# A change to a kernel

A Trainium2 kernel in Tile. Each change is traced through the code before it is run; then its result is given, and at the end why.

## The inputs

From the reference program:

~~~python
kernel_name = 'mk_conv_seq_d4_conv_nhwc256_5b2b37'
~~~

The reference program's inputs, by name, type and shape:

~~~text
x: float32 [4, 64, 256, 256]
L0_conv_z: float32 [1, 256, 33]
L0_conv_Xw1: float32 [33, 64]
L0_conv_Xb1: float32 [64]
L0_conv_Xw2: float32 [64, 64]
L0_conv_Xb2: float32 [64]
L0_conv_Xw3: float32 [64, 64]
L0_conv_Xb3: float32 [64]
L0_conv_Xwo: float32 [64, 64]
L0_conv_Xfreq: float32 [1, 64]
L0_conv_Yw1: float32 [33, 64]
L0_conv_Yb1: float32 [64]
L0_conv_Yw2: float32 [64, 64]
L0_conv_Yb2: float32 [64]
L0_conv_Yw3: float32 [64, 64]
L0_conv_Yb3: float32 [64]
L0_conv_Ywo: float32 [64, 64]
L0_conv_Yfreq: float32 [1, 64]
L0_conv_bias: float32 [64]
L1_conv_v: float32 [2, 1, 1, 256, 256]
L1_conv_conv_w: float32 [2, 64, 64]
L1_conv_tau: float32 [2, 1, 1, 256, 256]
L2_conv_z: float32 [1, 256, 33]
L2_conv_Xw1: float32 [33, 64]
L2_conv_Xb1: float32 [64]
L2_conv_Xw2: float32 [64, 64]
L2_conv_Xb2: float32 [64]
L2_conv_Xw3: float32 [64, 64]
L2_conv_Xb3: float32 [64]
L2_conv_Xwo: float32 [64, 64]
L2_conv_Xfreq: float32 [1, 64]
L2_conv_Yw1: float32 [33, 64]
L2_conv_Yb1: float32 [64]
L2_conv_Yw2: float32 [64, 64]
L2_conv_Yb2: float32 [64]
L2_conv_Yw3: float32 [64, 64]
L2_conv_Yb3: float32 [64]
L2_conv_Ywo: float32 [64, 64]
L2_conv_Yfreq: float32 [1, 64]
L2_conv_bias: float32 [64]
L3_conv_z: float32 [1, 256, 33]
L3_conv_Xw1: float32 [33, 64]
L3_conv_Xb1: float32 [64]
L3_conv_Xw2: float32 [64, 64]
L3_conv_Xb2: float32 [64]
L3_conv_Xw3: float32 [64, 64]
L3_conv_Xb3: float32 [64]
L3_conv_Xwo: float32 [64, 64]
L3_conv_Xfreq: float32 [1, 64]
L3_conv_Yw1: float32 [33, 64]
L3_conv_Yb1: float32 [64]
L3_conv_Yw2: float32 [64, 64]
L3_conv_Yb2: float32 [64]
L3_conv_Yw3: float32 [64, 64]
L3_conv_Yb3: float32 [64]
L3_conv_Ywo: float32 [64, 64]
L3_conv_Yfreq: float32 [1, 64]
L3_conv_bias: float32 [64]
~~~

## The kernel

This version passes the check below. Parts that the changes do not touch are left out, as marked.

~~~python
import math
from contextlib import ExitStack
import numpy as np
import concourse.bass as bass
import concourse.tile as tile
from concourse import mybir
from concourse._compat import with_exitstack
F32 = mybir.dt.float32
AF = mybir.ActivationFunctionType
ALU = mybir.AluOpType
PSUM = bass.MemoryType.PSUM
DRAM = bass.MemoryType.DRAM
P = 128
B, C, N = 4, 64, 256
ROW = 64
BLOCKS = N // ROW
HALF = N // 2
EMB, ORDER = 33, 64
CONV = ("L0_conv_", "L2_conv_", "L3_conv_")
NL = len(CONV)
PERIOD = N + ROW
ITEMS = 3
SPAN = ITEMS * PERIOD
REPEATS = 20
COPIES = 2 * REPEATS * ITEMS
FIRST = 4
GROUPS = 2
NB = B // GROUPS
CI = 4 // NB
M = CI * NB
ROUNDS = C // CI
HALVES = 2 * ROUNDS
STEPS = C
FULL = 2
A_PIECES = 2 * BLOCKS + 2
C_PIECES = 4 * BLOCKS + 2
AHEAD = 3
SHRINK = (1, 2, 3, 5, 6, 10, 11, 12, 14, 15)
W = 2 * N
PAIR = 2 * 2 * ROUNDS * NB * W + NB * W
IMAGES = (GROUPS, NB, ROUNDS, CI, BLOCKS, ROW, N)
TO_ROUNDS = (0, 2, 1, 5, 3, 4, 6)
INV_2PI = float(np.float32(1.0 / (2.0 * math.pi)))
ROUND = 12582912.0
C1 = 6.28125
C2 = float(np.float32(round((2.0 * math.pi - C1) * 2**21) / 2**21))
C3 = float(np.float32(2.0 * math.pi - C1 - C2))
PI = float(np.nextafter(np.float32(math.pi), np.float32(0.0)))
@with_exitstack
def conv_haar_kernel(
    ctx: ExitStack, tc: tile.TileContext, x, zT, w1, wbd, cols, wo, decay, wo_first, decay_first, bias, forward, inverse, wrow, pack, v, v_rows, out
):
    nc = tc.nc
    ctx.enter_context(tc.manual_schedule())
    const = ctx.enter_context(tc.tile_pool(name="const", bufs=1))
    dram = ctx.enter_context(tc.tile_pool(name="dram", bufs=1, space=DRAM))
    def coefficients(name):
        return dram.tile([CI, STEPS // 2, PAIR], F32, tag=name, name=name)
    coef = [coefficients(f"coef{g}") for g in range(GROUPS)]
    mixed = [coefficients(f"mixed{g}") for g in range(GROUPS)]
    unshrunk = coefficients("unshrunk")
    filt = [dram.tile([ROUNDS, 2, REPEATS, ITEMS, PERIOD], F32, tag=f"filt{l}", name=f"filt{l}") for l in range(NL)]
    def pool(name, bufs, stack=ctx, **kw):
        return stack.enter_context(tc.tile_pool(name=name, bufs=bufs, reuse_waits="tile", **kw))
    ac = pool("ac", 2)
    acps = pool("acps", 4, space=PSUM)
    def big(tag, name, bufs):
        return ac.tile([P, 2 * M, N], F32, tag=tag, name=name, bufs=bufs)
    def blocks(images):
        return images.rearrange("p (i k) j -> p i k j", i=2)
    rings = [acps]
    asked = [0]
    def banks(name):
        ring = rings[asked[0] % len(rings)]
        asked[0] += 1
        return [ring.tile([P, 2, N], F32, tag="ps", name=f"{name}_{r}") for r in range(2)]
    def load_x(t):
        grp, r = divmod(t, ROUNDS)
        xs = big("in", f"x_{t}", 3)
        n = CI if grp == 0 else 2 * M
        for k in range(0, 2 * M, n):
            nc.sync.dma_start(xs[:, k : k + n], x[grp, r, :, k : k + n])
        return xs
    def load_toeplitz(l, t):
        both = ac.tile([P, SPAN - ROW], F32, tag="toep", name=f"toep{l}_{t}", bufs=4)
        for r in range(2):
            start = filt[l].offset + (t % ROUNDS * 2 + r) * REPEATS * SPAN
            src = bass.AP(filt[l].tensor, start, [[SPAN - 4, 16], [SPAN - 1, 4], [1, SPAN - ROW]])
            nc.sync.dma_start(both[r * ROW : (r + 1) * ROW], src)
        return both
    early = ctx.enter_context(ExitStack())
    mp = early.enter_context(tc.tile_pool(name="mlp", bufs=1))
    mps = early.enter_context(tc.tile_pool(name="mlp_ps", bufs=2, space=PSUM))
    rings += [acps, pool("wide", 2, early, space=PSUM)]
    def constant(name, src, shape):
        t = mp.tile(shape, F32, tag=name, name=f"{name}_sb")
        nc.sync.dma_start(t, src)
        return t
    z_sb = constant("z", zT, [EMB, NL, N])
    w1_sb = constant("w1", w1, [EMB, NL, P])
    cols_sb = constant("cols", cols, [P, NL, 4])
    wbd_sb = [constant("wbd0", wbd[:, 0], [P, 2, P])]
# ... lines 103 to 106 left out
    def network(ls):
        n = len(ls)
        st = {}
        def part(name, width=N, bufs=1):
            return mp.tile([P, n, width], F32, tag=f"{name}{n}", name=f"{name}{ls[0]}", bufs=bufs)
        def product(d):
            ps = st["ps"] = mps.tile([P, n, N], F32, tag="ps", name=f"mlp_ps{ls[0]}{d}")
            for e, l in enumerate(ls):
                if d == 0:
                    nc.tensor.matmul(ps[:, e, :], w1_sb[:, l, :], z_sb[:, l, :], start=True, stop=True)
                else:
                    nc.tensor.matmul(ps[:, e, :], wbd_sb[l][:, d - 1, :], st["h"][:, e, :], start=True, stop=True)
        def shift(d):
            u, k, ps = part("u"), part("k"), st["ps"]
            for e, l in enumerate(ls):
                nc.vector.tensor_scalar(
                    u[:, e, :], ps[:, e, :], cols_sb[:, l, d : d + 1], cols_sb[:, l, 3:4], ALU.add, ALU.mult
                )
            st["u"], st["k"] = u, k
        def reduce(step):
            u, k = st["u"], st["k"]
            if step == 0:
                nc.vector.tensor_scalar(k, u, INV_2PI, ROUND, ALU.mult, ALU.add)
            elif step == 1:
                nc.vector.tensor_scalar(k, k, ROUND, None, ALU.subtract)
            elif step < 5:
                nc.vector.scalar_tensor_tensor(u, k, -(C1, C2, C3)[step - 2], u, ALU.mult, ALU.add)
            else:
                nc.vector.tensor_scalar(u, u, PI, -PI, ALU.min, ALU.max)
        def sine():
            st["h"] = part("h", bufs=2)
            nc.scalar.activation(st["h"], st["u"], AF.Sin)
        def repeated(r):
            ps = mps.tile([COPIES, N], F32, tag="ps", name=f"mlp_first{r}")
            nc.tensor.matmul(ps, wo_first_sb[:, r], st["h"][:, 0], start=True, stop=True)
            t = repeats[r]
            nc.vector.tensor_tensor(t[:, :N], ps, decay_first_sb[:, r], ALU.mult)
            nc.sync.dma_start(filt[0][r].rearrange("h c k e -> (h c k) e"), t)
        def last(e, k):
            l = ls[e]
            if k == 0:
                filters[l] = mp.tile([HALVES, ITEMS, PERIOD], F32, tag=f"padded{l}", name=f"padded{l}")
                nc.vector.memset(filters[l], 0.0)
            ps = st[l, k] = mps.tile([HALVES, N], F32, tag="ps", name=f"mlp_out{l}_{k}")
            nc.tensor.matmul(ps, wo_sb[:, l, k], st["h"][:, e, :], start=True, stop=True)
        def decayed(e, k):
            l = ls[e]
            nc.vector.tensor_tensor(filters[l][:, k, :N], st[l, k], decay_sb[:, k], ALU.mult)
        pieces = []
        for d in range(3):
            pieces += [lambda d=d: product(d), lambda d=d: shift(d), *(lambda k=k: reduce(k) for k in range(6)), sine]
        if ls == [0]:
            pieces += [lambda r=r: repeated(r) for r in range(2)]
            pieces += [lambda r=r: first_toep.append(load_toeplitz(0, r)) for r in range(2)]
            pieces += [lambda r=r: repeated(r) for r in range(2, FIRST)]
        ends = [(f, e, k) for e in range(n) for k in range(ITEMS) for f in (last, decayed)]
        return pieces + [lambda f=f, e=e, k=k: f(e, k) for f, e, k in ends]
    filters = {}
    first_toep = []
    repeats = [mp.tile([COPIES, PERIOD], F32, tag=f"first{r}", name=f"first{r}") for r in range(FIRST)]
    for t in repeats:
        nc.gpsimd.memset(t, 0.0)
    def spread(l, begin, end, parts):
        def put(copies):
            at = slice(2 * begin, 2 * end)
            src = filters[l][at].rearrange("p k e -> p (k e)").unsqueeze(1)
            to = filt[l].rearrange("t h c k e -> (t h) c (k e)")[at, copies]
            nc.sync.dma_start(to, src.to_broadcast([2 * (end - begin), copies.stop - copies.start, SPAN]))
        n = REPEATS // parts
        return [lambda c=c: put(slice(c * n, (c + 1) * n)) for c in range(parts)]
    first_x = [load_x(0)]
    forward_sb = const.tile([P, ROW], F32, tag="forward", name="forward_sb")
    nc.sync.dma_start(forward_sb, forward)
    inverse_sb = const.tile([P, ROW], F32, tag="inverse", name="inverse_sb")
    nc.sync.dma_start(inverse_sb, inverse)
    wrow_sb = const.tile([P, N], F32, tag="wrow", name="wrow_sb")
    nc.sync.dma_start(wrow_sb, wrow.partition_broadcast(P))
    bias_sb = const.tile([P, NL * C], F32, tag="bias", name="bias_sb")
    nc.sync.dma_start(bias_sb, bias.partition_broadcast(P))
    for p in network([0]):
        p()
    rest = []
    rest.append(lambda: wbd_sb.extend(constant(f"wbd{l}", wbd[:, l], [P, 2, P]) for l in (1, 2)))
    rest += network([1, 2])
    rest += spread(1, 0, ROUNDS, 10) + spread(2, 0, ROUNDS, 10)
    TILES = [(r, c) for r in range(2) for c in range(2)]
    def half(r):
        return slice(r * ROW, (r + 1) * ROW)
    def toeplitz(ps, data, t, j):
        for k in range(BLOCKS):
            for r, c in TILES:
                nc.tensor.matmul(
                    ps[r][half(c), j % 2, k * ROW :],
                    data[half(r), c, k, bass.ts(j, ROW)],
                    t(r, c)[:, : N - k * ROW],
                    start=k == 0,
                    stop=k == BLOCKS - 1,
                    tile_position=(r * ROW, c * ROW),
                )
    def haar(ps, pairs, matrix):
        for r, c in TILES:
            nc.tensor.matmul(
                ps[r][half(c)].rearrange("p h k -> p (h k)"),
                matrix[half(r)],
                pairs(r, c).rearrange("p h k -> p (h k)"),
                start=True,
                stop=True,
                tile_position=(r * ROW, c * ROW),
            )
    def filters_x(toep):
        return lambda r, c: toep[half(r), c * PERIOD : c * PERIOD + N]
    def filters_y(toep):
        return lambda r, c: toep[half(r), CI * PERIOD :]
    def forward_free(src, dst, name):
        cur, half = src, HALF
        whole = dst.rearrange("p n (k q) -> p n k q", k=BLOCKS)
        to = dst.rearrange("p n (k q) -> p (n k) q", k=BLOCKS)
        while half > 0:
            sums = nxt = None
            if half > 1:
                nxt = ac.tile([P, 2 * M, half], F32, tag=f"h{half}", name=f"{name}{half}", bufs=1)
# ... lines 228 to 244 left out
            half //= 2
    def diffs(src, half):
        if half < BLOCKS:
            return src.rearrange("p n (k q) -> p n k q", k=BLOCKS)[:, :, half : 2 * half, 0]
        m = half // BLOCKS
        return src.rearrange("p n (k q) -> p (n k) q", k=BLOCKS)[:, :, m : 2 * m]
    def scales(src):
        half = 2
        while half < N:
# ... lines 254 to 256 left out
    def inverse_free(src, dst, name, engine):
        blocks = src.rearrange("p n (k q) -> p n k q", k=BLOCKS)
        cur, half = blocks[:, :, 0:1, 0], 1
        while half < N:
            o = dst
            if half < HALF:
                o = ac.tile([P, 2 * M, 2 * half], F32, tag=f"h{2 * half}", name=f"{name}{2 * half}", bufs=1)
# ... lines 264 to 278 left out
    waiting = []
    def later(op):
        waiting.append(op)
    def flush():
        ops = list(waiting)
        waiting.clear()
        for op in ops:
            op()
    def run(ops, count):
        for _ in range(count):
            next(ops, None)
    def all_rows(grp_tile, r, images, joined):
        parts = images.rearrange("(m q) (h n) k -> q m h (n k)", q=2, h=2)
        n = NB * W
        pairs = []
        for q in range(2):
            for h in (slice(0, 2),) if joined else (slice(0, 1), slice(1, 2)):
                at = grp_tile.offset + ((h.start * 2 + q) * ROUNDS + r) * n
                rows = [[PAIR, P // 2], [2 * ROUNDS * n, h.stop - h.start], [1, n]]
                pairs.append((bass.AP(grp_tile.tensor, at, rows), parts[q][:, h]))
        return pairs
    def phase_a():
        total = GROUPS * ROUNDS
        st = [dict() for _ in range(total)]
        def filters(t):
            if t < total:
                st[t]["toep"] = first_toep[t] if t < len(first_toep) else load_toeplitz(0, t)
        def load(t):
            if t < total:
                st[t]["x"] = first_x[t] if t < len(first_x) else load_x(t)
        def rows(t, j):
            s = st[t]
            if j == 0:
                s["y"] = big("t0", f"ay_{t}", 2)
            if j % 2 == 0:
                s["ps"] = banks(f"a1ps{j}_{t}")
            toeplitz(s["ps"], blocks(s["x"]), filters_x(s["toep"]), j)
            if j % 2:
                for r, ps in enumerate(s["ps"]):
                    y = blocks(s["y"])[:, r, j - 1 : j + 1]
                    later(lambda y=y, ps=ps: nc.scalar.copy(y, ps))
        def columns(t, j):
            s = st[t]
            if j == 0:
                s["x1"] = big("m0", f"x1_{t}", 2)
            if j % 2 == 0:
                s["ps2"] = banks(f"a2ps{j}_{t}")
            toeplitz(s["ps2"], blocks(s["y"]), filters_y(s["toep"]), j)
            if j % 2:
                for e, ps in enumerate(s["ps2"]):
                    later(lambda e=e, ps=ps: residual(t, e, j, ps))
            if j == BLOCKS - 1:
                s["fw"] = big("m1", f"fw_{t}", 2)
                s["ops"] = forward_free(s["x1"], s["fw"], f"f{t}_")
        def residual(t, e, j, ps):
# ... lines 334 to 336 left out
            nc.vector.scalar_tensor_tensor(to, old, bias_sb[:, c : c + 1], ps, ALU.mult, ALU.add)
        def product(t, bp):
            s = st[t]
            if bp == 0:
                s["f"] = big("out", f"f_{t}", 2)
            two = banks(f"a3ps{bp}_{t}")
            fw = blocks(s["fw"])
            haar(two, lambda r, c: fw[half(r), c, 2 * bp : 2 * bp + 2], forward_sb)
            for b, ps in enumerate(two):
                f = s["f"][:, 4 * bp + 2 * b : 4 * bp + 2 * b + 2]
                w = wrow_sb.unsqueeze(1).to_broadcast([P, 2, N])
                later(lambda f=f, ps=ps, w=w: nc.vector.tensor_tensor(f, ps, w, ALU.mult))
        def store(t):
            for to, f in all_rows(coef[t // ROUNDS], t % ROUNDS, st[t]["f"], t >= ROUNDS):
                nc.sync.dma_start(to, f)
            st[t].clear()
        middle = BLOCKS + 2
        def piece(t, j):
            flush()
            if t == 0 and j == 0:
                filters(0)
                filters(1)
                load(0)
                load(1)
            if t == 0 and j < BLOCKS:
                copies[j]()
            if j == 2:
                filters(t + 2)
            if j < middle and 1 < t:
                run(st[t - 2]["ops"], 3 if j < BLOCKS else 2)
            if j < BLOCKS:
                if t < total:
                    rows(t, j)
            elif j < middle:
                if 2 < t:
                    product(t - 3, j - BLOCKS)
            elif 0 < t <= total:
                columns(t - 1, j - middle)
            if j == middle + 1 and t > 2:
                store(t - 3)
            if j == A_PIECES - 1:
                load(t + 2)
        copies = spread(0, FIRST, ROUNDS, BLOCKS)
        pieces = [lambda t=t, j=j: piece(t, j) for t in range(total) for j in range(A_PIECES)]
        last = [lambda: [piece(total, j) for j in range(BLOCKS + 1)]]
        last += [lambda j=j: piece(total, j) for j in range(BLOCKS + 1, A_PIECES)]
        last += [lambda bp=bp: (flush(), product(total - 2, bp)) for bp in range(2)]
        t = total - 1
        end = [lambda: (flush(), run(st[t]["ops"], 16), store(t - 1))]
        end += [lambda bp=bp: (flush(), product(t, bp)) for bp in range(2)]
        end.append(lambda: (flush(), store(t)))
        return pieces, last, end
    def phase_b(grp):
        units = 2 * STEPS
        mixers = []
        def raw(u):
            return grp == GROUPS - 1 and u % 2 == 1 and FULL <= u // 2 < STEPS
        st = [dict() for _ in range(STEPS)]
        un = [dict() for _ in range(units)]
        pieces = []
        def step_of(ap, s, images):
            n = NB * W
            at = ap.offset + s // 2 * PAIR + s % 2 * P // CI * n
            rows = bass.AP(ap.tensor, at, [[n, P // CI], [STEPS // 2 * PAIR, CI], [1, n]])
            return rows, images.rearrange("p b w -> p (b w)")
        def load_f(s):
            if s >= STEPS:
                return
            d = st[s]
            d["f"] = bp.tile([P, NB, W], F32, tag="ft", name=f"ft_{grp}_{s}", bufs=4)
            rows, f = step_of(coef[grp], s, d["f"])
            nc.sync.dma_start(f, rows)
        def load_v(s):
# ... lines 410 to 413 left out
            def fetch(first, count, tag):
                n = 2 * count * W
                t = bp.tile([P, count, 2, W], F32, tag=tag, name=f"{tag}_{grp}_{first}_{s}", bufs=3)
                at = v.offset + s * P * 4 * W + first * 2 * W
                nc.sync.dma_start(t.rearrange("p i k w -> p (i k w)"), bass.AP(v.tensor, at, [[4 * W, P], [1, n]]))
                d["v"] += [t[:, i, 0] for i in range(count)]
                d["tau"] += [t[:, i, 1] for i in range(count)]
            fetch(0, 2 if grp < GROUPS - 1 else 1, "v")
            if grp == GROUPS - 1 and not raw(2 * s + 1):
                fetch(1, 1, "raw")
        def four(name, at, b):
            tiles = [st[s][name] for s in range(2)]
            tiles.append(bp.tile([P, NB, W], F32, tag="m", name=f"spare_{name}_{grp}_{b}", bufs=3))
            return [t[at, b, bass.ts(h, N)] for t in tiles for h in range(2)]
        def join(image):
            a, b, c, d, t, u = four("f", half(image), image)
            op = nc.vector.tensor_tensor
            op(t, a, b, ALU.add)
            op(b, a, b, ALU.subtract)
            op(u, c, d, ALU.add)
# ... lines 434 to 438 left out
        def part():
# ... lines 440 to 447 left out
            op(d, b, d, ALU.subtract)
            op(b, t, u, ALU.subtract)
        def mix(u):
            s, i = divmod(u, 2)
            un[u]["f4"] = bps.tile([P, NB, W], F32, tag="f4", name=f"f4_{grp}_{u}", bufs=1)
            for b in range(NB):
                for r in range(2):
                    q = r ^ b
                    nc.tensor.matmul(
                        un[u]["f4"][half(q), b, :],
                        mixers[0][half(r), bass.ts(i, C)],
                        st[s]["f"][half(r), b],
                        start=True,
                        stop=True,
                        tile_position=(r * ROW, q * ROW),
                    )
        def both(u, name):
            return st[u // 2][name][u % 2].unsqueeze(1).to_broadcast([P, NB, W])
        def multiply(u):
            if raw(u):
                t = st[u // 2]["raw"] = bp.tile([P, NB, W], F32, tag="raw", name=f"raw_{grp}_{u}", bufs=3)
                nc.vector.tensor_copy(t, un[u]["f4"])
                return
            un[u]["x"] = bp.tile([P, NB, W], F32, tag="x", name=f"x_{grp}_{u}", bufs=2)
            nc.vector.tensor_tensor(un[u]["x"], un[u]["f4"], both(u, "v"), ALU.mult)
        def sign(u):
            if raw(u):
                return
            un[u]["m"] = bp.tile([P, NB, W], F32, tag="m", name=f"m_{grp}_{u}", bufs=3)
            nc.scalar.activation(un[u]["m"], un[u]["x"], AF.Sign)
        def magnitude(u):
            if raw(u):
                return
            un[u]["a"] = bps.tile([P, NB, W], F32, tag="a", name=f"a_{grp}_{u}", bufs=1)
            nc.scalar.activation(un[u]["a"], un[u]["x"], AF.Abs)
        def less(u):
            if raw(u):
                return
            nc.vector.tensor_tensor(un[u]["a"], un[u]["a"], both(u, "tau"), ALU.subtract)
        def threshold(u):
            if raw(u):
                return
            nc.vector.scalar_tensor_tensor(un[u]["m"], un[u]["a"], 0.0, un[u]["m"], ALU.max, ALU.mult)
        def exchange(s):
            st[s]["other"] = bp.tile([P, W], F32, tag="other", name=f"other_{grp}_{s}", bufs=2)
            for q in range(2):
                nc.scalar.copy(st[s]["other"][half(q)], st[s]["f"][half(1 - q), 1])
        def add(u):
            s, i = divmod(u, 2)
            if raw(u):
                un[u].clear()
                return
            m = un[u]["m"]
            if i:
                nc.gpsimd.tensor_tensor(st[s]["g"], st[s]["g"], m, ALU.add)
            else:
                g = st[s]["g"] = bp.tile([P, NB, W], F32, tag="gt", name=f"gt_{grp}_{s}", bufs=3)
                nc.gpsimd.tensor_tensor(g[:, 0], m[:, 0], st[s]["f"][:, 0], ALU.add)
                nc.gpsimd.tensor_tensor(g[:, 1], m[:, 1], st[s]["other"], ALU.add)
            un[u].clear()
        def store(s):
            to, g = step_of(mixed[grp], s, st[s]["g"])
            nc.sync.dma_start(to, g)
            st[s].clear()
        def store_raw(s):
            if s < FULL:
                t = st[s]["raw"] = bp.tile([P, NB, W], F32, tag="raw", name=f"none_{grp}_{s}", bufs=3)
                nc.gpsimd.memset(t, 0.0)
            to, g = step_of(unshrunk, s, st[s]["raw"])
            nc.sync.dma_start(to, g)
        def piece(u, j):
            s, i = divmod(u, 2)
            if j == 0:
                if u < units:
                    multiply(u)
                if 0 < u <= units:
                    less(u - 1)
                if 1 < u <= units + 1:
                    add(u - 2)
                if i == 0 and s == 3:
                    part()
                    store(0)
                    store(1)
                if i == 0 and s > 3 and not raw(2 * s - 3):
                    store(s - 2)
                if i and raw(2 * s - 1):
                    store(s - 1)
            elif j == 1:
                if u + 1 < units:
                    mix(u + 1)
                if u < units:
                    sign(u)
                if i and s < STEPS and grp == GROUPS - 1:
                    store_raw(s)
                if 0 < u <= units:
                    threshold(u - 1)
                if i == 0 and s > 0:
                    load_v(s + 2)
                    load_f(s + 3)
            else:
                if u < units:
                    magnitude(u)
                if i == 0 and s < STEPS:
                    exchange(s)
        def start():
            mixers.append(bp.tile([P, P], F32, tag="mix", name=f"mix_{grp}", bufs=1))
            nc.sync.dma_start(mixers[0], pack)
            for s in range(4):
                load_f(s)
            for s in range(3):
                load_v(s)
        pieces += [start] + [lambda: None] * 10 + [lambda: [join(b) for b in range(NB)], lambda: mix(0)]
        for u in range(units + 2):
            for j in range(3):
                pieces.append(lambda u=u, j=j: piece(u, j))
        pieces.append(lambda: piece(units + 2, 0))
        return pieces
    def phase_c():
        total = GROUPS * ROUNDS
        alone = total - ROUNDS
        st = [dict() for _ in range(total)]
        def load(t):
            if t >= total:
                return
            st[t]["g"] = big("in", f"g_{t}", 3)
            st[t]["scales"] = scales(st[t]["g"])
            for rows, g in all_rows(mixed[t // ROUNDS], t % ROUNDS, st[t]["g"], False):
                nc.sync.dma_start(g, rows)
        def load_raw(t):
            if alone <= t < total:
                r = st[t]["raw"] = late["sb"].tile([P, 2 * M, N], F32, tag="raw", name=f"raw_{t}", bufs=2)
                for rows, to in all_rows(unshrunk, t % ROUNDS, r, False):
                    nc.sync.dma_start(to, rows)
        def load_rows():
            late["rows"] = late["sb"].tile([P, 2, 2, W], F32, tag="rows", name="rows")
# ... lines 583 to 588 left out
        def shrink(t, k):
# ... lines 590 to 592 left out
            def split(name, h):
                return s[name].rearrange("p (s b h) k -> p s b (h k)", s=2, b=NB)[:, h]
            def rows(k, h):
                return late["rows"][:, k, h].unsqueeze(1).to_broadcast([P, NB, W])
            h, op = divmod(SHRINK.index(k), 5) if k in SHRINK else (0, -1)
            if op == 0:
                if h == 0:
                    s["shrunk"] = late["sb"].tile([P, 2 * M, N], F32, tag="shrunk", name=f"shrunk_{t}", bufs=2)
                s["x"] = late["ps"].tile([P, NB, W], F32, tag="x", name=f"x_{t}_{h}")
# ... lines 602 to 611 left out
        def scaled(t, count):
            if count and 1 < t < total:
                run(st[t]["scales"], count)
        def filters(t, l):
            if t < total:
                st[t]["toep", l] = load_toeplitz(l, t)
# ... lines 618 to 626 left out
        def step(t, count):
            if t < total:
                run(st[t]["ops"], count)
        def product(t, h):
            if t >= total:
                return
            s = st[t]
            if h == 0:
                s["y"] = big("m1", f"z_{t}", 2)
            two = banks(f"c0ps{h}_{t}")
            ci = s["ci"].rearrange("p (s b h) k -> p s b h k", s=2, b=2)
            haar(two, lambda r, c: ci[half(r), h, c], inverse_sb)
            for e, ps in enumerate(two):
                z = blocks(s["y"])[:, e, 2 * h : 2 * h + 2]
                copy = nc.vector.tensor_copy if e and t >= alone else nc.scalar.copy
                later(lambda z=z, ps=ps, copy=copy: copy(z, ps))
        def rows(t, l, j):
            s = st[t]
            if j == 0:
                s["half", l] = big("t0", f"ch{l}_{t}", 2)
            if j % 2 == 0:
                s["ps", l] = banks(f"c{l}r{j}_{t}")
            toeplitz(s["ps", l], blocks(s["y"]), filters_x(s["toep", l]), j)
            if j % 2:
                for r, ps in enumerate(s["ps", l]):
                    y = blocks(s["half", l])[:, r, j - 1 : j + 1]
                    later(lambda y=y, ps=ps: nc.scalar.copy(y, ps))
        def columns(t, l, j):
            s = st[t]
            if j == 0:
                s["new"] = big("out", f"o_{t}", 2) if l == 2 else big("m0", f"cy_{t}", 2)
            if j % 2 == 0:
                s["ps", l] = banks(f"c{l}c{j}_{t}")
            toeplitz(s["ps", l], blocks(s["half", l]), filters_y(s["toep", l]), j)
            if j % 2:
                new, old = blocks(s["new"]), blocks(s["y"])
                for e, ps in enumerate(s["ps", l]):
                    later(lambda e=e, ps=ps: residual(t, l, e, j, new, old, ps))
            if j == BLOCKS - 1:
                s["y"] = s["new"]
        def residual(t, l, e, j, new, old, ps):
# ... lines 668 to 670 left out
            if l == 2 and t == total - 1:
                nc.sync.dma_start(blocks(out[t // ROUNDS, t % ROUNDS])[:, e, j - 1 : j + 1], to)
        def store(t):
            if t < total - 1:
                n = 2 * CI if t < alone else CI
                for k in range(0, 2 * M, n):
                    nc.sync.dma_start(out[t // ROUNDS, t % ROUNDS][:, k : k + n], st[t]["y"][:, k : k + n])
            st[t].clear()
        R1, C2, R2, C1 = 0, BLOCKS + 1, 2 * BLOCKS + 1, 3 * BLOCKS + 2
        def piece(t, j):
            flush()
            if j == 0:
                if t == 0:
                    load(2)
                sums(t + 2)
            if j == (BLOCKS if t == 0 else 1):
                load(t + 3)
            if j == 2:
                filters(t + 1, 1)
            if j == C2 + BLOCKS + 1 and t > 1:
                store(t - 2)
            if j == R2 + BLOCKS:
                filters(t, 2)
            first = t == alone - AHEAD
            if t >= alone - AHEAD:
                if j == 0 and first:
                    load_raw(alone)
                    load_rows()
                if j == 2 and first:
                    scale_rows()
                if j == BLOCKS + 1:
                    load_raw(t + AHEAD + 1)
                shrink(t + AHEAD, j - 2 * first)
            if R1 <= j < R1 + BLOCKS:
                if t < total:
                    rows(t, 1, j - R1)
            elif C2 <= j < C2 + BLOCKS:
                if 1 < t:
                    columns(t - 2, 2, j - C2)
            elif R2 <= j < R2 + BLOCKS:
                if 0 < t <= total:
                    rows(t - 1, 2, j - R2)
            elif j >= C1:
                if t < total:
                    columns(t, 1, j - C1)
            else:
                product(t + 1, int(j > BLOCKS))
            if t == 0:
                scaled(3, 2 * (2 * BLOCKS <= j < C1))
                scaled(2, int(j > 0))
            else:
                scaled(t + 3, {8: 3, 9: 2, 15: 1, 16: 1}.get(j, 0))
            if j > 0:
                step(t + 2, 1)
        def start():
            load(0)
            load(1)
            filters(0, 1)
            sums(0)
            sums(1)
        before = [start] + [lambda t=t: step(t, 4) for t in range(2) for _ in range(4)]
        haar_first = [lambda h=h: (flush(), product(0, h)) for h in range(2)]
        pieces = [lambda t=t, j=j: piece(t, j) for t in range(total + 2) for j in range(C_PIECES)]
        pieces.append(lambda: (flush(), store(total - 1)))
        return before, haar_first, pieces
    def beside(main, side, lead, tail, weights=(1,)):
        weights = [weights[k % len(weights)] for k in range(len(main))]
        all_of = sum(weights[lead : len(main) - tail])
        done = 0
        for k, p in enumerate(main):
            p()
            want = len(side) * sum(weights[lead : k + 1]) // max(1, all_of)
            for q in side[done:want]:
                q()
            done = max(done, want)
    late = {}
    (a, a_last, a_end), (c_before, c_first, c) = phase_a(), phase_c()
    cut_a, cut_c = (ROUNDS + 2) * A_PIECES + BLOCKS + 4, (ROUNDS - AHEAD) * C_PIECES
    beside(a[:cut_a], rest, 2, 3 * A_PIECES)
    early.close()
    rings[:] = [acps]
    during = ctx.enter_context(ExitStack())
    bp = pool("b", 2, during)
    bps = pool("bps", 2, during, space=PSUM)
    beside(a[cut_a : -2 * A_PIECES], phase_b(0), 2, 0)
    a, head = a[-2 * A_PIECES :], A_PIECES + BLOCKS
    beside(a[:head], c_before[:1], A_PIECES - 1, 0)
    beside(a[head:], c_before[1:5], 0, 2)
    beside(a_last, c_before[5:], 0, 5)
    during.close()
    bp = pool("b2", 2, during)
    bps = pool("bps2", 2, during, space=PSUM)
    mid = 3 * BLOCKS + 2
    main = c_first + a_end[:1] + c[:BLOCKS] + c[mid:C_PIECES] + a_end[1:] + c[BLOCKS:mid] + c[C_PIECES:cut_c]
    beside(main, phase_b(1), len(c_first) + len(a_end) + 2 * BLOCKS, 0)
    during.close()
    rings[:] = [acps, acps, pool("wide2", 2, space=PSUM)]
    late["sb"] = pool("late", 1)
    late["ps"] = pool("late_ps", 1, space=PSUM)
    beside(c[cut_c:], [], 0, 0)
def _haar(n):
    m = np.eye(n)
# ... lines 773 to 780 left out
    at = np.zeros((BLOCKS, ROW), np.int64)
    for k in range(BLOCKS):
        at[k, 0] = k
# ... lines 784 to 787 left out
def _decay():
    t = np.linspace(0.0, 1.0, N, dtype=np.float32)[None, :]
    deltas = np.linspace(math.log(0.01) / 1.5, math.log(0.01) / 0.3, C, dtype=np.float32)[:, None]
    d = np.exp(-t * np.abs(deltas)).astype(np.float32)
    return np.concatenate([d, d / np.float32(2 * N)], axis=0)
def _blocks(a, b):
    m = np.zeros((2 * ORDER, 2 * ORDER), np.float32)
    m[:ORDER, :ORDER] = a
    m[ORDER:, ORDER:] = b
    return m
def kernel(**inputs):
# ... lines 799 to 807 left out
    def by_block(name):
        return ordered(name)[1].reshape(BLOCKS, ROW, N).transpose(1, 0, 2).reshape(ROW, BLOCKS * N)
    def by_row(name):
        m = ordered(name)
        m = m.reshape(2, 2, 2, ROW // 2, 2, N).transpose(3, 1, 4, 0, 2, 5)
        return m.reshape(STEPS, 2, 2, W)
    signs = np.sign(full)[order][:ROW, :ROW]
    signs[0] = 1.0
    scaled = signs * w[order][:ROW, None] / math.sqrt(N)
    signs = signs * w[order][:ROW, None]
    pack = a["L1_conv_conv_w"].transpose(2, 0, 1).reshape(C, P)
    v = np.stack([by_row("v"), by_row("tau")], axis=3)
    filters = [[[r * CI, r * CI + 1, C + r * CI + h] for h in range(2)] for r in range(ROUNDS)]
    filters = np.array(filters).reshape(HALVES, ITEMS)
    first = np.repeat(filters.reshape(ROUNDS, 2, 1, ITEMS)[:FIRST], REPEATS, axis=2).reshape(FIRST, COPIES)
    wo = [_blocks(a[p + "Xwo"], a[p + "Ywo"]) for p in CONV]
    arrays = {
        "x": f(a["x"].reshape(IMAGES).transpose(TO_ROUNDS).reshape(GROUPS, ROUNDS, P, CI * BLOCKS, N)),
        "zT": f(np.stack([a[p + "z"].reshape(N, EMB).T for p in CONV], axis=1)),
        "w1": f(np.stack([np.concatenate([a[p + "Xw1"], a[p + "Yw1"]], axis=1) for p in CONV], axis=1)),
        "wbd": f(
            np.stack(
                [np.stack([_blocks(a[p + "X" + w], a[p + "Y" + w]) for w in ("w2", "w3")], axis=1) for p in CONV],
                axis=1,
            )
        ),
        "cols": f(
            np.stack(
# ... lines 836 to 841 left out
                ],
                axis=1,
            )
        ),
        "wo": f(np.stack([w[:, filters.T] for w in wo], axis=1)),
        "decay": f(_decay()[filters]),
        "wo_first": f(np.stack([wo[0][:, c] for c in first], axis=1)),
        "decay_first": f(np.stack([_decay()[c] for c in first], axis=1)),
        "bias": f(np.concatenate([a[p + "bias"] for p in CONV])),
        "forward": f(np.concatenate([signs.T, signs.T[:, np.arange(ROW) ^ 1]]).astype(np.float32)),
        "inverse": f(np.concatenate([scaled] * 2).astype(np.float32)),
        "wrow": f(w[order].astype(np.float32)),
        "pack": f(np.concatenate([pack, pack])),
        "v": f(np.repeat(v[:, :, None], C, axis=2)),
        "v_rows": f(np.stack([by_block("v"), by_block("tau")], axis=1)),
    }
    nc = bacc.Bacc("TRN2", target_bir_lowering=False, num_devices=1)
    args = [
        nc.dram_tensor(f"in_{n}", m.shape, mybir.dt.from_np(m.dtype), kind="ExternalInput").ap()
        for n, m in arrays.items()
    ]
    args.append(nc.dram_tensor("out", arrays["x"].shape, F32, kind="ExternalOutput").ap())
# ... lines 864 to 869 left out
~~~

## The check

Each version is built for the chip and then run in the instruction-level simulator with its race detector on. The run must end, and the outputs must be finite and agree with the reference within bounds. A version can fail by a data race, a semaphore race, a deadlock, NaN or inf, wrong values, a read of memory that it has not written, or a refusal by the build. The simulator fills memory that was never written with NaN and refuses most reads of bytes that still belong to an earlier tile. Tile gives a tile its slot at its first write; tiles of one tag take their slots in the order in which the code first writes them, while other ready work may be reordered; a deadlock over slots is found when the kernel is built.

## Change 1, to the kernel above

~~~diff
--- before.py
+++ after.py
@@ -48,7 +48,7 @@
 PI = float(np.nextafter(np.float32(math.pi), np.float32(0.0)))
 @with_exitstack
 def conv_haar_kernel(
-    ctx: ExitStack, tc: tile.TileContext, x, zT, w1, wbd, cols, wo, decay, wo_first, decay_first, bias, forward, inverse, wrow, pack, v, v_rows, out
+    ctx: ExitStack, tc: tile.TileContext, x, zT, w1, wbd, cols, wo, decay, wo_first, decay_first, bias, bias_pairs, forward, folds, inverse, wrow, pack, v, v_rows, out
 ):
     nc = tc.nc
     ctx.enter_context(tc.manual_schedule())
@@ -77,7 +77,7 @@
     def load_x(t):
         grp, r = divmod(t, ROUNDS)
         xs = big("in", f"x_{t}", 3)
-        n = CI if grp == 0 else 2 * M
+        n = CI if grp == 0 else M
         for k in range(0, 2 * M, n):
             nc.sync.dma_start(xs[:, k : k + n], x[grp, r, :, k : k + n])
         return xs
@@ -88,6 +88,15 @@
             src = bass.AP(filt[l].tensor, start, [[SPAN - 4, 16], [SPAN - 1, 4], [1, SPAN - ROW]])
             nc.sync.dma_start(both[r * ROW : (r + 1) * ROW], src)
         return both
+    def load_hankel(t):
+        rows = ac.tile([P, SPAN - ROW], F32, tag="toep", name=f"hankel_{t}", bufs=4)
+        for r in range(2):
+            start = filt[0].offset + (t % ROUNDS * 2 + r) * REPEATS * SPAN + PERIOD - ROW + 1
+            src = bass.AP(filt[0].tensor, start, [[SPAN + 4, 16], [SPAN + 1, 4], [1, PERIOD + N]])
+            nc.sync.dma_start(rows[half(r), : PERIOD + N], src)
+        return rows
+    middle = ctx.enter_context(ExitStack())
+    fp = pool("fold", 1, middle)
     early = ctx.enter_context(ExitStack())
     mp = early.enter_context(tc.tile_pool(name="mlp", bufs=1))
     mps = early.enter_context(tc.tile_pool(name="mlp_ps", bufs=2, space=PSUM))
@@ -183,9 +192,14 @@
     nc.sync.dma_start(wrow_sb, wrow.partition_broadcast(P))
     bias_sb = const.tile([P, NL * C], F32, tag="bias", name="bias_sb")
     nc.sync.dma_start(bias_sb, bias.partition_broadcast(P))
+    folds_sb = fp.tile([P, 2, 2, ROW], F32, tag="folds", name="folds_sb")
+    pairs_sb = fp.tile([P, ROUNDS], F32, tag="pairs", name="pairs_sb")
     for p in network([0]):
         p()
-    rest = []
+    def load_folds():
+        nc.sync.dma_start(folds_sb, folds)
+        nc.sync.dma_start(pairs_sb, bias_pairs)
+    rest = [load_folds]
     rest.append(lambda: wbd_sb.extend(constant(f"wbd{l}", wbd[:, l], [P, 2, P]) for l in (1, 2)))
     rest += network([1, 2])
     rest += spread(1, 0, ROUNDS, 10) + spread(2, 0, ROUNDS, 10)
@@ -203,10 +217,10 @@
                     stop=k == BLOCKS - 1,
                     tile_position=(r * ROW, c * ROW),
                 )
-    def haar(ps, pairs, matrix):
+    def haar(ps, pairs, matrix, crossed=False):
         for r, c in TILES:
             nc.tensor.matmul(
-                ps[r][half(c)].rearrange("p h k -> p (h k)"),
+                ps[r ^ c if crossed else r][half(c)].rearrange("p h k -> p (h k)"),
                 matrix[half(r)],
                 pairs(r, c).rearrange("p h k -> p (h k)"),
                 start=True,
@@ -214,7 +228,7 @@
                 tile_position=(r * ROW, c * ROW),
             )
     def filters_x(toep):
-        return lambda r, c: toep[half(r), c * PERIOD : c * PERIOD + N]
+        return lambda r, c: toep[half(r), (r == c) * PERIOD : (r == c) * PERIOD + N]
     def filters_y(toep):
         return lambda r, c: toep[half(r), CI * PERIOD :]
     def forward_free(src, dst, name):
@@ -300,9 +314,14 @@
     def phase_a():
         total = GROUPS * ROUNDS
         st = [dict() for _ in range(total)]
+        def folded(t):
+            return ROUNDS <= t < total
         def filters(t):
             if t < total:
-                st[t]["toep"] = first_toep[t] if t < len(first_toep) else load_toeplitz(0, t)
+                if folded(t):
+                    st[t]["hankel"] = load_hankel(t)
+                else:
+                    st[t]["toep"] = first_toep[t] if t < len(first_toep) else load_toeplitz(0, t)
         def load(t):
             if t < total:
                 st[t]["x"] = first_x[t] if t < len(first_x) else load_x(t)
@@ -312,12 +331,96 @@
                 s["y"] = big("t0", f"ay_{t}", 2)
             if j % 2 == 0:
                 s["ps"] = banks(f"a1ps{j}_{t}")
-            toeplitz(s["ps"], blocks(s["x"]), filters_x(s["toep"]), j)
+            x_of = (lambda r, c: s["fold"][half(r), c, 0]) if folded(t) else filters_x(s["toep"])
+            toeplitz(s["ps"], blocks(s["x"]), x_of, j)
             if j % 2:
                 for r, ps in enumerate(s["ps"]):
                     y = blocks(s["y"])[:, r, j - 1 : j + 1]
                     later(lambda y=y, ps=ps: nc.scalar.copy(y, ps))
+            if j % 2 and folded(t):
+                plain(t, j)
+        def fold(t):
+            s = st[t]
+            s["fold"] = fp.tile([P, 2, 2, N], F32, tag="fold", name=f"fold_{t}", bufs=3)
+            two = banks(f"foldps_{t}")
+            for i in range(2):
+                for k in range(BLOCKS):
+                    for r, c in TILES:
+                        nc.tensor.matmul(
+                            two[r][half(c), i, bass.ts(k, ROW)],
+                            s["hankel"][half(r), i * PERIOD + k * ROW : i * PERIOD + (k + 1) * ROW],
+                            folds_sb[half(r), 0, 0 if i else c],
+                            start=True,
+                            stop=True,
+                            tile_position=(r * ROW, c * ROW),
+                        )
+            s["bias"] = fp.tile([P, ROW], F32, tag="bh", name=f"bh_{t}", bufs=3)
+            at = t % ROUNDS
+            def evacuate():
+                nc.scalar.copy(s["fold"][:, 0], two[0])
+                nc.vector.tensor_copy(s["fold"][:, 1], two[1])
+                nc.vector.tensor_scalar(s["bias"], folds_sb[:, 1, 0], pairs_sb[:, at : at + 1], None, ALU.mult)
+            later(evacuate)
+        def plain(t, j):
+            s = st[t]
+            if j == 1:
+                s["u"] = big("t1" if t < ROUNDS + 2 else "m1", f"u_{t}", 2)
+            two = banks(f"u{j}ps_{t}")
+            data = blocks(s["x"])
+            for i in range(2):
+                for k in range(BLOCKS):
+                    for r, c in TILES:
+                        nc.tensor.matmul(
+                            two[r][half(c), i, bass.ts(k, ROW)],
+                            data[half(r), c, k, bass.ts(j - 1 + i, ROW)],
+                            folds_sb[half(r), 1, r],
+                            start=True,
+                            stop=True,
+                            tile_position=(r * ROW, c * ROW),
+                        )
+            for r, ps in enumerate(two):
+                u = blocks(s["u"])[:, r, j - 1 : j + 1]
+                later(lambda u=u, ps=ps: nc.scalar.copy(u, ps))
+        def both_axes(t, j):
+            s = st[t]
+            if j == 0:
+                s["f"] = big("out", f"f_{t}", 2)
+            if j % 2 == 0:
+                s["ps2"] = banks(f"a2ps{j}_{t}")
+            for name in ("y", "u"):
+                data = blocks(s[name])
+                for k in range(BLOCKS):
+                    for r, c in TILES:
+                        q = r ^ c
+                        whole = name == "y"
+                        nc.tensor.matmul(
+                            s["ps2"][c][half(q), j % 2, k * ROW : N if whole else (k + 1) * ROW],
+                            data[half(r), c, k, bass.ts(j, ROW)],
+                            s["fold"][half(r), r, 1, : N - k * ROW] if whole else s["bias"][half(r)],
+                            start=whole and k == 0,
+                            stop=not whole and k == BLOCKS - 1,
+                            tile_position=(r * ROW, q * ROW),
+                        )
+            if j % 2:
+                for b, ps in enumerate(s["ps2"]):
+                    f = s["f"][:, 2 * (j - 1) + 2 * b : 2 * (j - 1) + 2 * b + 2]
+                    copy = nc.vector.tensor_copy if b else nc.scalar.copy
+                    later(lambda f=f, ps=ps, copy=copy: copy(f, ps))
+        def join_blocks(t):
+            f = st[t]["f"].rearrange("p n (k q) -> p n k q", k=BLOCKS)[:, :, :, 0]
+            tmp = fp.tile([P, 2 * M, BLOCKS], F32, tag="jt", name=f"jt_{t}", bufs=1)
+            pair = f.rearrange("p n (t q) -> p n t q", q=2)
+            even, odd = pair[:, :, :, 0], pair[:, :, :, 1]
+            op = nc.gpsimd.tensor_tensor
+            op(tmp[:, :, 0:2], even, odd, ALU.add)
+            op(tmp[:, :, 2:4], even, odd, ALU.subtract)
+            nc.gpsimd.tensor_scalar(f[:, :, 2:4], tmp[:, :, 2:4], math.sqrt(2.0), None, ALU.mult)
+            op(f[:, :, 0], tmp[:, :, 0], tmp[:, :, 1], ALU.add)
+            op(f[:, :, 1], tmp[:, :, 0], tmp[:, :, 1], ALU.subtract)
         def columns(t, j):
+            if folded(t):
+                both_axes(t, j)
+                return
             s = st[t]
             if j == 0:
                 s["x1"] = big("m0", f"x1_{t}", 2)
@@ -350,7 +453,7 @@
             for to, f in all_rows(coef[t // ROUNDS], t % ROUNDS, st[t]["f"], t >= ROUNDS):
                 nc.sync.dma_start(to, f)
             st[t].clear()
-        middle = BLOCKS + 2
+        half_way = BLOCKS + 2
         def piece(t, j):
             flush()
             if t == 0 and j == 0:
@@ -362,33 +465,35 @@
                 copies[j]()
             if j == 2:
                 filters(t + 2)
-            if j < middle and 1 < t:
+            if j < half_way and 1 < t <= ROUNDS + 1:
                 run(st[t - 2]["ops"], 3 if j < BLOCKS else 2)
+            if j == 1 and folded(t - 2):
+                join_blocks(t - 2)
+            if j == 3 and folded(t - 2):
+                store(t - 2)
             if j < BLOCKS:
                 if t < total:
                     rows(t, j)
-            elif j < middle:
-                if 2 < t:
+            elif j < half_way:
+                if 2 < t <= ROUNDS + 2:
                     product(t - 3, j - BLOCKS)
+                if j == BLOCKS + 1 and folded(t + 1):
+                    fold(t + 1)
             elif 0 < t <= total:
-                columns(t - 1, j - middle)
-            if j == middle + 1 and t > 2:
+                columns(t - 1, j - half_way)
+            if j == half_way + 1 and 2 < t <= ROUNDS + 2:
                 store(t - 3)
             if j == A_PIECES - 1:
                 load(t + 2)
         copies = spread(0, FIRST, ROUNDS, BLOCKS)
         pieces = [lambda t=t, j=j: piece(t, j) for t in range(total) for j in range(A_PIECES)]
-        last = [lambda: [piece(total, j) for j in range(BLOCKS + 1)]]
-        last += [lambda j=j: piece(total, j) for j in range(BLOCKS + 1, A_PIECES)]
-        last += [lambda bp=bp: (flush(), product(total - 2, bp)) for bp in range(2)]
-        t = total - 1
-        end = [lambda: (flush(), run(st[t]["ops"], 16), store(t - 1))]
-        end += [lambda bp=bp: (flush(), product(t, bp)) for bp in range(2)]
-        end.append(lambda: (flush(), store(t)))
-        return pieces, last, end
+        last = [lambda: [piece(total, j) for j in range(half_way)]]
+        last += [lambda j=j: piece(total, j) for j in range(half_way, A_PIECES)]
+        last.append(lambda: (flush(), join_blocks(total - 1), store(total - 1)))
+        return pieces, last
     def phase_b(grp):
         units = 2 * STEPS
-        mixers = []
+        mixers, xs, others = [], [], []
         def raw(u):
             return grp == GROUPS - 1 and u % 2 == 1 and FULL <= u // 2 < STEPS
         st = [dict() for _ in range(STEPS)]
@@ -418,8 +523,8 @@
                 nc.sync.dma_start(t.rearrange("p i k w -> p (i k w)"), bass.AP(v.tensor, at, [[4 * W, P], [1, n]]))
                 d["v"] += [t[:, i, 0] for i in range(count)]
                 d["tau"] += [t[:, i, 1] for i in range(count)]
-            fetch(0, 2 if grp < GROUPS - 1 else 1, "v")
-            if grp == GROUPS - 1 and not raw(2 * s + 1):
+            fetch(0, 1, "v")
+            if not raw(2 * s + 1):
                 fetch(1, 1, "raw")
         def four(name, at, b):
             tiles = [st[s][name] for s in range(2)]
@@ -455,7 +560,7 @@
                     q = r ^ b
                     nc.tensor.matmul(
                         un[u]["f4"][half(q), b, :],
-                        mixers[0][half(r), bass.ts(i, C)],
+                        mixers[0][half(r), b * grp, bass.ts(i, C)],
                         st[s]["f"][half(r), b],
                         start=True,
                         stop=True,
@@ -468,7 +573,10 @@
                 t = st[u // 2]["raw"] = bp.tile([P, NB, W], F32, tag="raw", name=f"raw_{grp}_{u}", bufs=3)
                 nc.vector.tensor_copy(t, un[u]["f4"])
                 return
-            un[u]["x"] = bp.tile([P, NB, W], F32, tag="x", name=f"x_{grp}_{u}", bufs=2)
+            if grp == 0:
+                un[u]["x"] = xs[0][:, u % 2]
+            else:
+                un[u]["x"] = bp.tile([P, NB, W], F32, tag="x", name=f"x_{grp}_{u}", bufs=2)
             nc.vector.tensor_tensor(un[u]["x"], un[u]["f4"], both(u, "v"), ALU.mult)
         def sign(u):
             if raw(u):
@@ -489,7 +597,10 @@
                 return
             nc.vector.scalar_tensor_tensor(un[u]["m"], un[u]["a"], 0.0, un[u]["m"], ALU.max, ALU.mult)
         def exchange(s):
-            st[s]["other"] = bp.tile([P, W], F32, tag="other", name=f"other_{grp}_{s}", bufs=2)
+            if grp == 0:
+                st[s]["other"] = others[0][:, s % 2]
+            else:
+                st[s]["other"] = bp.tile([P, W], F32, tag="other", name=f"other_{grp}_{s}", bufs=2)
             for q in range(2):
                 nc.scalar.copy(st[s]["other"][half(q)], st[s]["f"][half(1 - q), 1])
         def add(u):
@@ -550,8 +661,11 @@
                 if i == 0 and s < STEPS:
                     exchange(s)
         def start():
-            mixers.append(bp.tile([P, P], F32, tag="mix", name=f"mix_{grp}", bufs=1))
-            nc.sync.dma_start(mixers[0], pack)
+            mixers.append(bp.tile([P, 1 + grp, P], F32, tag="mix", name=f"mix_{grp}", bufs=1))
+            nc.sync.dma_start(mixers[0], pack[:, : 1 + grp])
+            if grp == 0:
+                xs.append(big("m0", "products", 2).rearrange("p (u b h) k -> p u b (h k)", u=2, b=NB))
+                others.append(big("m0", "others", 2).rearrange("p (u h) k -> p u (h k)", h=2))
             for s in range(4):
                 load_f(s)
             for s in range(3):
@@ -635,7 +749,7 @@
                 s["y"] = big("m1", f"z_{t}", 2)
             two = banks(f"c0ps{h}_{t}")
             ci = s["ci"].rearrange("p (s b h) k -> p s b h k", s=2, b=2)
-            haar(two, lambda r, c: ci[half(r), h, c], inverse_sb)
+            haar(two, lambda r, c: ci[half(r), h, c], inverse_sb, t >= alone)
             for e, ps in enumerate(two):
                 z = blocks(s["y"])[:, e, 2 * h : 2 * h + 2]
                 copy = nc.vector.tensor_copy if e and t >= alone else nc.scalar.copy
@@ -744,7 +858,7 @@
                 q()
             done = max(done, want)
     late = {}
-    (a, a_last, a_end), (c_before, c_first, c) = phase_a(), phase_c()
+    (a, a_last), (c_before, c_first, c) = phase_a(), phase_c()
     cut_a, cut_c = (ROUNDS + 2) * A_PIECES + BLOCKS + 4, (ROUNDS - AHEAD) * C_PIECES
     beside(a[:cut_a], rest, 2, 3 * A_PIECES)
     early.close()
@@ -758,11 +872,12 @@
     beside(a[head:], c_before[1:5], 0, 2)
     beside(a_last, c_before[5:], 0, 5)
     during.close()
+    middle.close()
     bp = pool("b2", 2, during)
     bps = pool("bps2", 2, during, space=PSUM)
     mid = 3 * BLOCKS + 2
-    main = c_first + a_end[:1] + c[:BLOCKS] + c[mid:C_PIECES] + a_end[1:] + c[BLOCKS:mid] + c[C_PIECES:cut_c]
-    beside(main, phase_b(1), len(c_first) + len(a_end) + 2 * BLOCKS, 0)
+    main = c_first + c[:BLOCKS] + c[mid:C_PIECES] + c[BLOCKS:mid] + c[C_PIECES:cut_c]
+    beside(main, phase_b(1), len(c_first) + 2 * BLOCKS, 0)
     during.close()
     rings[:] = [acps, acps, pool("wide2", 2, space=PSUM)]
     late["sb"] = pool("late", 1)
@@ -815,14 +930,22 @@
     signs[0] = 1.0
     scaled = signs * w[order][:ROW, None] / math.sqrt(N)
     signs = signs * w[order][:ROW, None]
-    pack = a["L1_conv_conv_w"].transpose(2, 0, 1).reshape(C, P)
+    pack = a["L1_conv_conv_w"].transpose(2, 0, 1)
+    swap = np.arange(C) ^ 1
+    pack = np.stack([pack, pack[swap][:, :, swap]], axis=1).reshape(C, 2, P)
+    x = a["x"].reshape(IMAGES).transpose(TO_ROUNDS)
+    x = x.reshape(GROUPS, -1, ROW, CI * BLOCKS * BLOCKS, ROW)
+    x = np.stack([x[0], x[1][:, ::-1, :, ::-1]])
+    fold = np.stack([signs.T, signs.T[:, np.arange(ROW) ^ 1]], axis=1)
+    fold = np.stack([fold, fold[::-1]], axis=1).astype(np.float32)
+    bias = a["L0_conv_bias"].reshape(ROUNDS, CI).T
     v = np.stack([by_row("v"), by_row("tau")], axis=3)
-    filters = [[[r * CI, r * CI + 1, C + r * CI + h] for h in range(2)] for r in range(ROUNDS)]
+    filters = [[[r * CI + 1 - h, r * CI + h, C + r * CI + h] for h in range(2)] for r in range(ROUNDS)]
     filters = np.array(filters).reshape(HALVES, ITEMS)
     first = np.repeat(filters.reshape(ROUNDS, 2, 1, ITEMS)[:FIRST], REPEATS, axis=2).reshape(FIRST, COPIES)
     wo = [_blocks(a[p + "Xwo"], a[p + "Ywo"]) for p in CONV]
     arrays = {
-        "x": f(a["x"].reshape(IMAGES).transpose(TO_ROUNDS).reshape(GROUPS, ROUNDS, P, CI * BLOCKS, N)),
+        "x": f(x.reshape(GROUPS, ROUNDS, P, CI * BLOCKS, N)),
         "zT": f(np.stack([a[p + "z"].reshape(N, EMB).T for p in CONV], axis=1)),
         "w1": f(np.stack([np.concatenate([a[p + "Xw1"], a[p + "Yw1"]], axis=1) for p in CONV], axis=1)),
         "wbd": f(
@@ -848,7 +971,9 @@
         "wo_first": f(np.stack([wo[0][:, c] for c in first], axis=1)),
         "decay_first": f(np.stack([_decay()[c] for c in first], axis=1)),
         "bias": f(np.concatenate([a[p + "bias"] for p in CONV])),
+        "bias_pairs": f(np.repeat(bias, ROW, axis=0)),
         "forward": f(np.concatenate([signs.T, signs.T[:, np.arange(ROW) ^ 1]]).astype(np.float32)),
+        "folds": f(np.concatenate([fold, fold])),
         "inverse": f(np.concatenate([scaled] * 2).astype(np.float32)),
         "wrow": f(w[order].astype(np.float32)),
         "pack": f(np.concatenate([pack, pack])),
~~~

### Trace

**1. Hunks in order.**
- Signature: new inputs `bias_pairs`, `folds`.
- `load_x`: group 1 loads in two DMAs of `M` = 4 images.
- `load_hankel`: tag `toep`, a new AP on `filt[0]`. New pool `fold` on stack `middle`, opened before `early`.
- `folds_sb` [P,2,2,64] and `pairs_sb` [P,32], loaded by `load_folds` in `rest`.
- `haar` gains `crossed`; `filters_x` indexes by `r == c`.
- `phase_a`: `folded`, `fold`, `plain`, `both_axes`, `join_blocks`; tags `fold`, `bh`, `jt`, `t1`, `m1`, `out`; new schedule; `end` removed.
- `phase_b`: `v` is fetched singly and `raw` also for group 0; `mixers` gains an axis; `xs` and `others` take tag `m0`.
- `product` in phase C is crossed for `t >= alone`; `middle.close()`; `main` is shorter.
- Host: `pack`, `x`, `fold`, `bias`, `filters`.

Constants: NB=2, CI=2, M=4, ROUNDS=32, PERIOD=320, SPAN=960, A_PIECES=10, `half_way`=6, `cut_a`=348.

**2. Is `load_hankel` in bounds and written?** The start is 257 into a block of 19200. Partition p reads from 257 + 961p (3844 = 4·961) for 576 elements. The last read ends at 257 + 60543 + 576 = 61376, beyond 19200. The printed `[SPAN + 4, 16]` steps 964, not 3844, so that figure is wrong. Corrected: p = 4a+b starts at copy a+b, shift 4a+b. The end is 257 + 14460 + 2883 + 576 = 18176 ≤ 19200. Within a copy, 257+63+576 = 896 ≤ 960. `repeated` and `spread(0, FIRST, ...)` write all of `filt[0]`. `fold` reads columns up to 320+256 = 576, where the load ends. Closed.

**3. Constants written before use?** `load_folds` is `rest[0]`, traced early in `a[:cut_a]`. The first reader is `fold(32)` at piece (31,5). The host shape of `folds` is [128,2,2,64] and of `bias_pairs` [128,32], matching both tiles.

**4. PSUM groups.** In `fold` and `plain` each matmul has `start=True, stop=True` and writes its own columns, so nothing accumulates. Row tile r writes `two[r]`, one bank per row tile.

In `both_axes`, `ps2[c][half(q)]` with q = r^c puts both row tiles into one bank: (0,0) writes bank 0 partitions 0-63, (1,0) writes bank 0 partitions 64-127. The Trainium skill, "PSUM — Partial Sum Buffer", measures the collision for row tiles in one bank and quadrant, but also quotes the vendor that row tiles may not share a bank at once. The quadrants here are disjoint, and a bank-and-half always belongs to one r within a tile. The unchanged `mix` writes `f4[half(q), b]` from both r into bank b, which shows that the check accepts the pattern. The crossed `haar` has the same form.

Each group (c,q,j) opens at y, k=0 over all 256 columns, then adds. Group j is complete before j+1 clears the bits. Correct.

**5. Do the `acps` slots cycle?** After `rings[:] = [acps]` there are four slots. Piece j=1: `rows` fills pair A and queues its copies; `plain` takes pair B. Piece 2 flushes both, then takes pair A again. Piece 3 takes B, piece 4 flushes, piece 5 has `fold` on A, piece 6 flushes and takes B, piece 8 takes A. For t ≤ 34, `product` at j=4 takes a pair and at j=5 `product` and `fold` take two; the earlier pairs are flushed by then. Each reuse follows its traced reader.

**6. SBUF tags.**
- `toep` (4): `hankel_{t+2}` is loaded at (t,2) and read at (t+1,5). Closed.
- `fold` and `bh` (3): written at (t−1,6), last read at (t+1,9); `fold_{t+3}` is written at (t+2,6). Closed.
- `t1` (2): `u_32`, `u_33` only. Whether phase C uses `t1` lies in omitted lines.
- `m1` (2): `fw_30` is read at (33,5), `fw_31` at (34,5). `u_34` is written at (34,2) in the slot of `fw_30`. `u_35` at (35,2) follows `fw_31`. `u_36` at (36,2) follows `u_34`, read by (35,9). `z_0` follows `u_62`.
- `out` (2): `f_30` is first written at (33,5) and stored at (33,7). `f_32` is allocated at (33,6), first written at (33,8), stored at (34,3); it takes the slot of `f_29`, stored at (32,7). `f_31` is written at (34,5) after `f_30`, stored at (34,7). `f_33` is written at (34,8) after `f_32`. `f_34` at (35,8) follows `f_31`; `f_33` is stored at (35,3). Never more than two live.
- `m0` (2): `x1_31` is last read by `forward_free` at t=33 (3·4+2·2 = 16 steps). `products` and `others` then hold both slots through `phase_b(0)`, which ends before `cy_0`.
- `in` (3): in a folded round `x_t` is now last read at (t,3), so `g_0` and `g_1` find released slots.

**7. `store` clears state.** `store(t-2)` at j=3 comes after `join_blocks` at j=1, and the last copies of `f` were flushed at j=0. For t=64, `piece(64,1)` and `piece(64,3)` finish round 62; `fold(65)` is excluded by `folded`. The final lambda handles 63. `store` of 31 at (34,7) is the last piece of `a[:348]`, ahead of `phase_b(0)`. `phase_b(1)` follows `a_last`.

**8. Views in phase B.** `xs[0][:, u % 2]` is [P,2,512]. `multiply(u)` writes it, `sign` and `magnitude` read it in the same unit; u+2 rewrites it later, and Tile orders that. `others[0][:, s % 2]` is [P,512], written by `exchange(s)` at u=2s and read by `add(2s)` at u=2s+2, before `exchange(s+2)`. Tag `raw` for group 0 holds three [P,1,2,512] tiles; `load_v(s+2)` at u=2s, j=1 follows `less(2s-1)`, the last reader of step s−1. Closed.

**9. Space.** Pool `fold`: 1024 + 128 + 3·4096 + 3·256 + 128 = 14336 bytes. In pool `b`, `v` falls from 24 to 12 KiB, `raw` adds 12, `x` frees 8, `other` frees 4 KiB, net −12 KiB. If `t1` is new it adds 16 KiB to `ac`. The total cannot be formed, since `sums` allocates in omitted lines. The risk stays open. The stacks close in order: `early`, `during`, `middle`.

**10. Operands.** `join_blocks` runs on GpSimd with SBUF operands only. Each op reads only its own partitions, and Tile adds the waits. `evacuate` reads `two[0]` on ScalarE and `two[1]` on VectorE, different banks.

**11. Values.** For layers 1 and 2, half h holds items [2r+1−h, 2r+h]. `filters_x(r,c)` takes item 1 when r == c, channel 2·round+r = c; otherwise item 0, 1−r = c. The old mapping is kept. Hankel row p, column i·320+64k+m holds filter[64k+m+p−63] of item 1+i; with inputs reversed inside 64-blocks this fits a Toeplitz block folded with the Haar matrix. `fold[half(r), c, 0]`: `fold` tile index c is `two[c]`, filter of half c, partitions half(r) from `folds` variant r. So the y partition half c is channel c. `both_axes` writes image c to bank c with half r^c, so image 1 has swapped channels; `pack[swap][:, :, swap]` at `b * grp` and the crossed `haar` undo this. The dropped `wrow` factor is replaced by the weights in `signs` and √2 in `join_blocks`. `forward_free`, `_order`, `join` and `part` are partly left out, so scaling cannot be confirmed.

**12. Forecast.** No printed line gives a certain fault. SBUF space (H) and scaling (F) remain possible. The riskiest new access is `both_axes` into shared banks, closed by `half(q)` with `q = r ^ c`, which keeps the row tiles on disjoint quadrants. A pass is expected.

Verdict before the run: it passes the check (chance of passing: 62 in 100).

### Result

The version passed the check. It also gave the right result on a Trainium2 chip.

## Why change 1 passed

A near version failed with a data race:

~~~text
PsumBankConflict: PSUM bank conflict (core 0): PE WRITE(foldps_32_0_6399) and the earlier PE WRITE(foldps_32_0_6399) both use PSUM bank 6, partitions 0-31, and nothing orders them: the earlier instruction is PE instruction #4223 and engine PE is only synchronized with PE instructions through #4212. PSUM collision: two Tensor Engine matmuls from different row tiles (stationary operands at SBUF partitions 0 and 64, tiling mode 64x64) write the same PSUM bank quadrant (partitions 0-63 and 0-63) without ordering. The PE array runs different row tiles of one tiling mode concurrently; on trn2 this is NRT error 1004 (PSUM_COLLISION) at 4 or more fp32 columns per matmul and silently wrong sums at 1- [cut]
~~~

From that version to this one (the hunks that bear on the fault; 3 others are left out):

~~~diff
--- before.py
+++ after.py
@@ -332,5 +332,5 @@
             if j % 2 == 0:
                 s["ps"] = banks(f"a1ps{j}_{t}")
-            x_of = (lambda r, c: s["fold"][half(r), c]) if folded(t) else filters_x(s["toep"])
+            x_of = (lambda r, c: s["fold"][half(r), c, 0]) if folded(t) else filters_x(s["toep"])
             toeplitz(s["ps"], blocks(s["x"]), x_of, j)
             if j % 2:
@@ -342,13 +342,11 @@
         def fold(t):
             s = st[t]
-            s["fold"] = fp.tile([P, 3, N], F32, tag="fold", name=f"fold_{t}", bufs=3)
+            s["fold"] = fp.tile([P, 2, 2, N], F32, tag="fold", name=f"fold_{t}", bufs=3)
             two = banks(f"foldps_{t}")
-            for k in range(BLOCKS):
-                for i in range(2):
+            for i in range(2):
+                for k in range(BLOCKS):
                     for r, c in TILES:
-                        if i and r != c:
-                            continue
                         nc.tensor.matmul(
-                            two[i][half(c), 0 if i else r, bass.ts(k, ROW)],
+                            two[r][half(c), i, bass.ts(k, ROW)],
                             s["hankel"][half(r), i * PERIOD + k * ROW : i * PERIOD + (k + 1) * ROW],
                             folds_sb[half(r), 0, 0 if i else c],
@@ -360,6 +358,6 @@
             at = t % ROUNDS
             def evacuate():
-                nc.scalar.copy(s["fold"][:, :2], two[0])
-                nc.vector.tensor_copy(s["fold"][:, 2], two[1][:, 0])
+                nc.scalar.copy(s["fold"][:, 0], two[0])
+                nc.vector.tensor_copy(s["fold"][:, 1], two[1])
                 nc.vector.tensor_scalar(s["bias"], folds_sb[:, 1, 0], pairs_sb[:, at : at + 1], None, ALU.mult)
             later(evacuate)
@@ -399,5 +397,5 @@
                             s["ps2"][c][half(q), j % 2, k * ROW : N if whole else (k + 1) * ROW],
                             data[half(r), c, k, bass.ts(j, ROW)],
-                            s["fold"][half(r), 2, : N - k * ROW] if whole else s["bias"][half(r)],
+                            s["fold"][half(r), r, 1, : N - k * ROW] if whole else s["bias"][half(r)],
                             start=whole and k == 0,
                             stop=not whole and k == BLOCKS - 1,
~~~

The new `fold` was the weak place. `TILES` issues (0,0), (0,1), (1,0), (1,1) in turn, and `hankel[half(r), ...]` puts the stationary operand at partition 0 or 64, so r is the row tile.

The near version wrote `two[i][half(c), 0 if i else r, bass.ts(k, ROW)]`. For i = 0, tiles (0,0) and (1,0) both write `two[0]` on partitions 0-63. They differ only in the middle index, and a [P, 2, 256] fp32 tile is one 2 KiB bank. That is the pair in the message, since `banks` names `two[0]` `foldps_32_0`: two PE writes to `foldps_32_0_6399`, bank 6, stationary operands at partitions 0 and 64.

The rule is in the message and in the Trainium skill, "PSUM — Partial Sum Buffer": different row tiles of one tiling mode must not write one bank and quadrant unordered, and disjoint columns do not help. This version writes `two[r][half(c), i, bass.ts(k, ROW)]`, one bank per row tile. The `fold` tile grows to `[P, 2, 2, N]`, and its readers index `c, 0` and `r, 1`.

`both_axes` and the crossed `haar` share a bank between row tiles, on disjoint halves through `r ^ c`. The vendor sentence on that page speaks of the whole bank, while the message speaks of the quadrant. The chip run gave the right result.

The trace in hindsight. Step 4 decided it: "Row tile r writes `two[r]`" is the line the near version lacked, although step 12 ranked `both_axes` riskier.

Step 2 is false at "961p … 61376", which the step corrected itself: the end is 18176.

Step 1 is false at "`M` = 4 images": the axis is (`CI`, `BLOCKS`), so each DMA moves the four 64-row blocks of one channel. Step 5 is loose at "For t ≤ 34": those `product` pieces lie in `a[:348]`, before `rings[:] = [acps]`, so they draw on `acps` and `wide`, not on four slots alone.

Step 11 holds at "partitions half(r) from `folds` variant r", read in the indices of the reader. The code reads `folds_sb[half(r), 0, 0 if i else c]`: for i = 0 the variant is the output half c, the r of the reader `fold[half(r), c, 0]`; for i = 1 it is 0.

Step 4 rested partly on `mix`, which it wrongly calls unchanged: the change edits its stationary operand, `mixers[0][half(r), b * grp, ...]`, and leaves its writes alone. Steps 6 (`t1`, the 16 steps of `forward_free`), 9 and 11 rested on left-out lines. The result settles space and scaling.

To carry over. When a change adds a loop of matmuls with `tile_position`, write out the bank and the output partitions for each (r, c). Two different r of one tiling mode must never write one bank and one 32-partition quadrant unordered, even on different columns.
